# A change to a kernel

A Trainium2 kernel in raw Bass. Each change is traced through the code before it is run; then its result is given, and at the end why.

## The inputs

The reference program's inputs, by name, type and shape:

~~~text
x: float32 [16, 64, 256]
ctx_2048: float32 [16, 64, 256]
g_xattn: float32 [1]
g_ffn: float32 [1]
L0_xattn_ln_w: float32 [256]
L0_xattn_ln_b: float32 [256]
L0_xattn_wq: float32 [2048, 256]
L0_xattn_wq_scale: float32 []
L0_xattn_q_in_scale: float32 [256]
L0_xattn_wqx: float32 [2048, 256]
L0_xattn_wqx_scale: float32 []
L0_xattn_qx_in_scale: float32 [256]
L0_xattn_wk: float32 [1024, 256]
L0_xattn_wk_scale: float32 []
L0_xattn_k_in_scale: float32 [256]
L0_xattn_wv: float32 [1024, 256]
L0_xattn_wv_scale: float32 []
L0_xattn_v_in_scale: float32 [256]
L0_xattn_w_kv_x: float32 [2048, 256]
L0_xattn_qln_w: float32 [128]
L0_xattn_qln_b: float32 [128]
L0_xattn_kln_w: float32 [128]
L0_xattn_kln_b: float32 [128]
L0_xattn_qxln_w: float32 [128]
L0_xattn_qxln_b: float32 [128]
L0_xattn_kxln_w: float32 [128]
L0_xattn_kxln_b: float32 [128]
L0_xattn_wproj: float32 [256, 4096]
L0_xattn_proj_w_scale: float32 []
L0_xattn_proj_in_scale: float32 []
L0_xattn_proj_smooth: float32 [4096]
L0_ffn_router_w: float32 [16, 256]
L0_ffn_router_bias: float32 [16]
L0_ffn_Wu: float32 [16, 256, 128]
L0_ffn_Wg: float32 [16, 256, 128]
L0_ffn_Wd: float32 [16, 128, 256]
L0_ffn_Su: float32 [1, 256, 256]
L0_ffn_Sg: float32 [1, 256, 256]
L0_ffn_Sd: float32 [1, 256, 256]
~~~

## The kernel

This version passes the check below. Parts that the changes do not touch are left out, as marked.

~~~python
from contextlib import ExitStack
import numpy as np
import concourse.bass as bass
from concourse import mybir
F32 = mybir.dt.float32
F16 = mybir.dt.float16
BF16 = mybir.dt.bfloat16
U16 = mybir.dt.uint16
U32 = mybir.dt.uint32
ALU = mybir.AluOpType
ACT = mybir.ActivationFunctionType
AX = mybir.AxisListType
P = 128
NB, S, H = 16, 64, 256
TOK = NB * S
NT = TOK // P
HC = H // P
D = 128
NH, G = 16, 8
NE, TOPK, FE = 16, 2, 128
NSH = 2
NX = NE + NSH
EPS = 1e-5
FP8_MAX = 448.0
SCORE_SCALE = 1.0 / float(np.sqrt(D))
WKV_SCALE = 64.0
NROWV = 2 * NE + 8 + 2
CAP = TOK
SLOTS = NE * CAP
NBLK = 32
ROW = H + 1
WE = 3 * H
GROUPS = [(0, 7), (7, 8)]
ROWG = [(0, 6), (6, 7), (7, 8)]
FIRST = 6
NUNIT = NT + NBLK // 2
COL = {}
# ... lines 38 to 44 left out
NCOL = _n
BANKS = [("k", 0), ("q", 0), ("q", 1), ("v", 0),
# ... lines 47 to 49 left out
XORDER = ("k", "q", "v", "qx")
FOLDS = [(kind, b, c) for group in (BANKS[0:4], BANKS[4:8], BANKS[8:12], BANKS[12:16])
         for kind, b in group for c in range(2)]
NFOLD = len(FOLDS) // 4
ON_PE = [0]
for _kind, _b, _c in FOLDS:
    ON_PE.append(ON_PE[-1] + (_kind != "vx"))
def ge(eng, sem, value):
    if isinstance(value, int) and value <= 0:
        return
    eng.wait_ge(sem, value)
def live(n, back):
    return not isinstance(n, int) or 0 <= n - back < 4 * NT
def shared_tile(u):
    return u if u < FIRST else u - NBLK // 2 if u >= FIRST + NBLK // 2 else None
def run_steps(eng, step, between={}):
    for c in range(4):
        step(0, c)
    between.get(4, lambda: None)()
    with eng.Fori(1, NT - 1) as t:
        for c in range(4):
            step(t, c)
    for n in range(4 * (NT - 1), 4 * NT):
        between.get(n, lambda: None)()
        step(n // 4, n % 4)
def build(nc, x, cols, rowc, ident, cen, tri, slot, ctxT, wkvN, wqN, wkN, wvN, wqxN, wpT, rwT, wffn, out):
    ctx = ExitStack()
    with ctx:
        def sb(name, shape, dt):
            return ctx.enter_context(nc.sbuf_tensor(name, shape, dt))
        def bank(name):
            return ctx.enter_context(nc.psum_tensor(name, [P, 512], F32))
        def sem(name):
            return ctx.enter_context(nc.semaphore(name))
        NU = 4
        NHT = NT // 2
        XW = 4 * HC * P
# ... lines 87 to 102 left out
        NW = {"k": G * D, "q": NH * D, "v": G * D, "qx": NH * D}
# ... lines 104 to 145 left out
        NLH = 12
# ... lines 147 to 167 left out
        def carve(n):
            at[0] += n
            assert at[0] <= 22528
            return room[:, at[0] - n:at[0]]
# ... lines 172 to 174 left out
        zrow = [zrow_first, zrow_late]
# ... lines 176 to 178 left out
        zb = [carve(2 * ROW).rearrange("p (b r) -> p b r", b=2) for _ in range(3)]
# ... lines 180 to 211 left out
        bbase = sb("bbase", [P, 2], U32)
        bslot = sb("bslot", [P, NBLK], U32)
        zbuf = nc.dram_tensor("zbuf", [SLOTS + P, ROW], F32).ap()
        ybuf = nc.dram_tensor("ybuf", [TOPK * TOK, H], F32).ap()
        def fold_bank(j):
            if j >= NFOLD or j in (4, 5):
                return pv_ps[j % 2]
            return (headT_ps, probT_ps)[j % 2]
        def next_folds(n, i):
            if not isinstance(n, int) or n >= 3:
                return range(0)
            return range(NFOLD * (n + 1) + 2 * i, NFOLD * (n + 1) + 2 * i + 2)
        def fold_source(j):
            kind, b, c = FOLDS[j]
            o = slice(512 * b, 512 * b + 512)
            if kind == "vx":
                return vx_st[:, c, o], WKV_SCALE, [w[:, c, G * D + 512 * b:G * D + 512 * b + 512] for w in (wkvh, wkvl)]
            if kind == "kx":
                return fold_bank(j)[:, :], WKV_SCALE, [w[:, c, o] for w in (wkvh, wkvl)]
            return fold_bank(j)[:, :], col("in_" + kind, c), [w[kind][:, c, o] for w in (whi, wlo)]
        def col(name, c=0):
            a = COL[name][0] + c
            return colv[:, a:a + 1]
# ... lines 235 to 247 left out
        fill_done = sem("fill_done")
# ... lines 249 to 300 left out
        z_evac = sem("z_evac")
        logit_done = sem("logit_done")
        rows_done = sem("rows_done")
        rstat_done = sem("rstat_done")
        scale_done = sem("scale_done")
        twin_done = sem("twin_done")
        index_done = sem("index_done")
        rexp_in = sem("rexp_in")
# ... lines 309 to 311 left out
        pos_done = sem("pos_done")
        scattered = sem("scattered")
        table_done = sem("table_done")
        zb_ld = [sem(f"zb_ld{i}") for i in range(3)]
        idx_done = sem("idx_done")
        zbT_done = sem("zbT_done")
# ... lines 318 to 333 left out
        ZBANKS = [(proj_ps[0], 0, 2), (proj_ps[1], 2, 4), (proj_ps[0], 4, 6), (proj_ps[0], 6, 7), (out_ps, 7, 8)]
        def row_of(t, k):
            first = GROUPS[0][1]
            return zrow[0][:, t, k, :] if t < first else zrow[1][:, t - first, k, :]
        block = ctx.enter_context(nc.Block())
        @block.sync
        def _(sp):
# ... lines 341 to 350 left out
            sp.wait_ge(fill_ready, 1)
            sp.dma_start(zbuf.rearrange("(r p) w -> p r w", p=P),
                         fill[:, :].unsqueeze(1).to_broadcast([P, SLOTS // P + 1, ROW])).then_inc(fill_done, 16)
            sp.wait_ge(proj_done, 4 * NU * NT)
            for i in range(5):
                part = slice(0, NSH * WE) if i == 0 else slice((4 * i - 2) * WE, (4 * i + 2) * WE)
                sp.dma_start(wall[:, part], wffn[:, part]).then_inc(ld_we[i], 16)
            sp.wait_ge(table_done, 1)
            base = [sp.value_load(bbase[j:j + 1, 0:1], min_val=0, max_val=SLOTS) for j in range(2)]
            sp.wait_ge(fill_done, 16)
            sp.wait_ge(scattered, 16 * NT * TOPK)
            for s in range(NBLK // 2):
                if s >= 3:
                    sp.wait_ge(zbT_done, s - 2)
                    sp.wait_ge(idx_done, s - 2)
                for b in range(2):
                    sp.dma_start(zb[s % 3][:, b, :], zbuf[bass.ds(base[b], P), :]).then_inc(zb_ld[s % 3], 16)
                base = [sp.value_load(bbase[j:j + 1, 0:1], min_val=0, max_val=SLOTS)
                        for j in range(2 * s + 2, min(2 * s + 4, NBLK))]
            for i in range(3):
                sp.wait_ge(y_out[i], 32 * len(range(i, NBLK // 2, 3)))
            yrows = ybuf.rearrange("(k t p) d -> t p k d", k=TOPK, t=NT)
            for t in range(NT):
                sp.dma_start(yg[:, t, :, :], yrows[t]).then_inc(yg_ld[t], 16)
            for t in range(NT):
                sp.wait_ge(y_ready, t + 1)
                sp.dma_start(out[t * P:(t + 1) * P, :], xs[:, t * H:(t + 1) * H]).then_inc(stored, 16)
            sp.wait_ge(stored, 16 * NT)
        @block.gpsimd
        def _(gp):
            for k, w in (("k", wkN), ("q", wqN), ("v", wvN), ("qx", wqxN)):
                gp.dma_start(wraw[k].rearrange("p h i -> p (h i)"), w).then_inc(ld_w[k], 16)
            def load_output_weights():
                gp.wait_ge(ld_wkv, 16)
                gp.dma_start(wp[:, :, :], wpT.rearrange("(h p) o -> p h o", p=P)).then_inc(ld_wp, 16)
            def inputs_over_scale(T):
                gp.wait_ge(xT_evac, 4)
                ge(gp, xgrid_done, T)
                gp.tensor_tensor(xin[:, :].rearrange("p (j c t) -> p j c t", j=4, c=HC),
                                 xT[:, :, bass.ds(T * P, P)].unsqueeze(1).to_broadcast([P, 4, HC, P]),
                                 sinv[:, :].rearrange("p (j c) -> p j c", j=4).unsqueeze(3)
                                 .to_broadcast([P, 4, HC, P]), ALU.mult).then_inc(xin_done, 1)
# ... lines 393 to 399 left out
            def chained(sem, ins, count):
                ins.then_inc(sem, 1)
                gp.wait_ge(sem, count)
            xin16 = xin[:, :].bitcast(F16)
            def inputs_round(T):
                gp.wait_ge(xmag_done, T + 1)
                gp.tensor_tensor(xin16, xin[:, :], xm[:, :], ALU.add).then_inc(xbig_done, 1)
                gp.wait_ge(xbig_done, T + 1)
                gp.tensor_tensor(xq[:, bass.ds(T * XW, XW)], xin16, xm[:, :], ALU.subtract).then_inc(xgrid_done, 1)
            def variance(n, x):
                gp.wait_ge(bn_done, n + 1)
                ge(gp, coef_done, n)
                gp.tensor_tensor(va[:, :], st[:, :, 2], epsc[:, x, :], ALU.add).then_inc(var_done, 1)
                gp.wait_ge(var_done, n + 1)
                gp.tensor_tensor(vw[:, :], va[:, :], newt[:, 0, :], ALU.mult).then_inc(achain, 1)
            def coefficients(n):
                gp.wait_ge(achain, n + 1)
                gp.wait_ge(root_done, n + 1)
                chained(nchain, gp.tensor_tensor(nw[:, 0, :], vw[:, :], r0[:, :], ALU.mult), 3 * n + 1)
                chained(nchain, gp.tensor_tensor(nw[:, 1, :], nw[:, 0, :], r0[:, :], ALU.mult), 3 * n + 2)
                chained(nchain, gp.tensor_tensor(nw[:, 0, :], nw[:, 1, :], newt[:, 1, :], ALU.add), 3 * n + 3)
                ge(gp, norm0_done, n)
                ge(gp, norm1_done, n)
                ge(gp, norm2_done, n)
                gp.tensor_tensor(cw[:, :], nw[:, 0, :], r0[:, :], ALU.mult).then_inc(coef_done, 1)
            def norm_bank(n, c, i):
                r = raw[c % 2][i].rearrange("p (h d) -> p h d", d=D)
                gp.wait_ge(coef_done, n + 1)
                gp.tensor_tensor(r, r, cw[:, 4 * i:4 * i + 4].unsqueeze(2).to_broadcast([P, 4, D]), ALU.mult)\
                  .then_inc((norm0_done, norm1_done, norm2_done)[i], 1)
            def normalise(w, s):
                gp.wait_ge(rinv_done, w + 1)
                ge(gp, probT_done, w - 1)
                gp.tensor_tensor(probn[s].rearrange("p (g t) -> p g t", t=S),
                                 prob[s].rearrange("p (g t) -> p g t", t=S),
                                 rinv[:, s, :].unsqueeze(2).to_broadcast([P, 8, S]),
                                 ALU.mult).then_inc(probn_done, 1)
            def step(t, c):
                n = NU * t + c
                proj, attend = live(n, 0), live(n, 2)
                if attend:
                    normalise(n - 2, c % 2)
                if proj:
                    variance(n, c // 2)
                    coefficients(n)
                    norm_bank(n, c, 1)
                    norm_bank(n, c, 2)
                if c == 0 and live(n, -NU):
                    inputs_over_scale(t + 1)
                if c == 2 and live(n, -NU):
                    inputs_round(t + 1)
                if isinstance(n, int) and n == 0:
                    load_output_weights()
            def twin_rows(g):
                gp.wait_ge(rows_done, GROUPS[g][1])
                gp.tensor_copy(zrow[g][:, :, 1, 0:H], zrow[g][:, :, 0, 0:H]).then_inc(twin_done, 1)
            def scatter(g):
                gp.wait_ge(fill_done, 16)
                gp.wait_ge(index_done, g + 1)
                gp.wait_ge(twin_done, g + 1)
                gp.wait_ge(pos_done, g + 1)
                for t in range(*GROUPS[g]):
                    for k in range(TOPK):
                        gp.indirect_dma_start(zbuf, bass.IndirectOffsetOnAxis(pos[:, t, k:k + 1], 0),
                                              row_of(t, k), None).then_inc(scattered, 16)
            last = NU * NT
            run_steps(gp, step)
            normalise(last - 2, 0)
            twin_rows(0)
            normalise(last - 1, 1)
            scatter(0)
            scatter(1)
            def index_rows(s):
                gp.wait_ge(zb_ld[s % 3], 32 * (s // 3 + 1))
                for b in range(2):
                    ins = gp.tensor_copy(bslot[:, 2 * s + b:2 * s + b + 1], zb[s % 3][:, b, H:ROW].bitcast(U32))
                ins.then_inc(idx_done, 1)
            for s in range(3):
                index_rows(s)
            for s in range(NBLK // 2):
                gp.wait_ge(out_done, FIRST + s + 1)
                gp.wait_ge(idx_done, s + 1)
                for b in range(2):
                    gp.indirect_dma_start(ybuf, bass.IndirectOffsetOnAxis(bslot[:, 2 * s + b:2 * s + b + 1], 0),
                                          yb[s % 3][:, b, :], None, bounds_check=TOPK * TOK - 1,
                                          oob_is_err=False).then_inc(y_out[s % 3], 16)
                if s + 3 < NBLK // 2:
                    index_rows(s + 3)
        @block.scalar
        def _(act):
# ... lines 490 to 500 left out
            def root(n, src, mid, dst):
                act.wait_ge(ln_in, n + 1)
                act.activation(mid, src, ACT.Ln).then_inc(ln_mid, 1)
                act.wait_ge(ln_mid, n + 1)
                act.activation(dst, mid, ACT.Exp, scale=-0.5).then_inc(ln_root, 1)
            act.wait_ge(ld_small, 32)
            act.activation(cenb[:, :], cenf[:, :], ACT.Copy)
            act.activation(idb0[:, :], idf[:, :], ACT.Copy).then_inc(cen_done, 1)
            act.wait_ge(prep_done, 1)
            root(0, tw[:, 0, :], tw[:, 1, :], tw[:, 2, :])
            root(1, tw[:, 0, :], tw[:, 1, :], tw[:, 2, :])
            def fold_high(j):
                if FOLDS[j][0] == "vx":
                    act.wait_ge(ld_wkv, 16)
                else:
                    act.wait_ge(fold_done, ON_PE[j + 1])
                src, scale, (dst, _) = fold_source(j)
                act.activation(dst, src, ACT.Copy, scale=scale).then_inc(fold_hi, 1)
            for j in range(2):
                fold_high(j)
# ... lines 521 to 527 left out
            def evacuate(n, c, i):
                act.wait_ge(proj_done, 4 * n + i + 1)
                ge(act, headT_done, 3 * (n - 2) + i + 1)
                act.activation(raw[c % 2][i], proj_ps[i % 2][:, :], ACT.Copy).then_inc(proj_evac, 1)
            def values_out(t, c):
                n = NU * t + c
                act.wait_ge(proj_done, 4 * n + 4)
                ge(act, pv_done, n - 3)
                scale = col("s_v") if c < 2 else 1.0 / WKV_SCALE
                act.activation(vv[:, c, :], proj_ps[1][:, :], ACT.Copy, scale=scale).then_inc(v_full, 1)
            def roots(n):
                act.wait_ge(var_done, n + 1)
                act.activation(vl[:, :], va[:, :], ACT.Ln).then_inc(log_done, 1)
                act.wait_ge(log_done, n + 1)
                act.activation(r0[:, :], vl[:, :], ACT.Exp, scale=-0.5).then_inc(root_done, 1)
            def norm_bank0(n, c):
                act.wait_ge(coef_done, n + 1)
                for h in range(4):
                    r = raw[c % 2][0][:, h * D:(h + 1) * D]
                    ins = act.activation(r, r, ACT.Copy, scale=cw[:, h:h + 1])
                ins.then_inc(norm0_done, 1)
            def heads_out(n, c, i):
                kind, b = BANKS[4 * c + i]
                act.wait_ge(headT_done, 3 * n + i + 1)
                ge(act, score_done, n - 1)
                if isinstance(n, int) and n == 0 and i == 0:
                    act.wait_ge(fold_done, 2 * NFOLD)
                if kind in ("q", "qx"):
                    dst = qT[:, c % 2, 4 * (b % 2):4 * (b % 2) + 4, :]
                else:
                    dst = kT[:, c % 2, :, :]
                ps = (headT_ps, score_ps, headT_ps)[i]
                act.activation(dst, ps[:, :].rearrange("p (h t) -> p h t", h=4), ACT.Identity,
                               scale=col(kind + "w"), bias=col(kind + "b")).then_inc(headT_evac, 1)
            def expo(w, s):
                act.wait_ge(sub_done, w + 1)
                act.activation(prob[s], prob[s], ACT.Exp, scale=SCORE_SCALE).then_inc(exp_done, 1)
            def prob_copy(w, s):
                act.wait_ge(probT_done, w + 1)
                ge(act, pv_done, w - 1)
                act.activation(probT[s], probT_ps[:, :], ACT.Copy).then_inc(prob_out, 1)
            def step(t, c):
                n, before = NU * t + c, (c - 1) % NU
# ... lines 571 to 575 left out
                if live(n, 3):
                    prob_copy(n - 3, (c - 3) % 2)
                if heads:
                    norm_bank0(n - 1, before)
# ... lines 580 to 599 left out
                if proj:
                    roots(n)
            def z_out(i):
                ps, t0, t1 = ZBANKS[i]
                act.wait_ge(z_done, i + 1)
                act.activation(zT[:, :, t0 * P:t1 * P].rearrange("p c (t o) -> p c t o", o=P),
                               ps[:, 0:(t1 - t0) * HC * P].rearrange("p (t c o) -> p c t o", c=HC, o=P),
                               ACT.Copy).then_inc(z_evac, 1)
            def router_exp(g):
                act.wait_ge(rexp_in, g + 1)
                r = slice(*GROUPS[g])
                act.activation(expd[:, r, :], expd[:, r, :], ACT.Exp).then_inc(rexp_done, 1)
            def row_root(g):
                r = slice(*ROWG[g])
                root(2 + g, tw[:, 0, r], tw[:, 1, r], tw[:, 2, r])
            def rows_out(t):
                act.wait_ge(scale_done, 1 if t < ROWG[0][1] else 2)
                act.activation(row_of(t, 0)[:, 0:H], xs[:, t * H:(t + 1) * H], ACT.Identity, scale=tw[:, 2, t:t + 1],
                               bias=tn[:, 1, t:t + 1]).then_inc(rows_done, 1)
            def late_twins():
                act.wait_ge(rows_done, NT)
                act.activation(zrow[1][:, :, 1, 0:H], zrow[1][:, :, 0, 0:H], ACT.Copy).then_inc(twin_done, 1)
            def unit_silu(u):
                act.wait_ge(up_done, u + 1)
                ge(act, hid_done, u - 1)
                act.activation(sil[u % 2].rearrange("p (b f) -> p b f", b=2),
                               up_ps[u % 2][:, :].rearrange("p (b m f) -> p b m f", b=2, m=2)[:, :, 0, :],
                               ACT.Silu).then_inc(silu_done, 1)
            def block_rows(s):
                act.wait_ge(zbT_done, s + 1)
                ge(act, up_done, FIRST + s - 1)
                act.activation(zTb[s % 2].rearrange("p b c t -> p (b c t)"), zbT_ps[s % 2][:, :],
                               ACT.Copy).then_inc(zbT_evac, 1)
            def block_weights(s):
                base = [NSH * WE + act.value_load(bbase[j:j + 1, 1:2], min_val=0, max_val=(NE - 1) * WE)
                        for j in range(2 * s, 2 * s + 2)]
                ge(act, up_done, FIRST + s - 1)
                for b in range(2):
                    ins = act.activation(wup[s % 2][:, b, :], wall[:, bass.ds(base[b], 2 * H)], ACT.Copy)
                ins.then_inc(we_done, 1)
            last = NU * NT
            run_steps(act, step, {last - 3: lambda: row_root(0),
                                  last - 1: lambda: [rows_out(t) for t in range(0, 3)]})
            for t in range(3, 6):
                rows_out(t)
            z_out(0)
            prob_copy(last - 3, 1)
            norm_bank0(last - 1, 3)
            z_out(1)
            row_root(1)
            expo(last - 2, 0)
            rows_out(6)
            z_out(2)
            for i in range(3):
                heads_out(last - 1, 3, i)
            z_out(3)
            prob_copy(last - 2, 0)
            expo(last - 1, 1)
            act.preload_act_table_set("silu_and_others")
            unit_silu(0)
            unit_silu(1)
            prob_copy(last - 1, 1)
            act.preload_act_table_set("natural_log_exp_and_others")
            row_root(2)
            act.preload_act_table_set("silu_and_others")
            z_out(4)
            late_twins()
            for u in range(2, FIRST):
                unit_silu(u)
            act.wait_ge(table_done, 1)
            for i in range(1, 5):
                act.wait_ge(ld_we[i], 16)
            for i in range(2):
                block_weights(i)
                block_rows(i)
            for u in range(FIRST, NUNIT):
                unit_silu(u)
                if u - FIRST + 2 < NBLK // 2:
                    block_weights(u - FIRST + 2)
                    block_rows(u - FIRST + 2)
            act.preload_act_table_set("natural_log_exp_and_others")
            router_exp(0)
            router_exp(1)
        @block.tensor
        def _(pe):
            def fold(j):
# ... lines 686 to 688 left out
                if j == 4:
                    pe.wait_ge(xT_evac, 4)
                ge(pe, fold_lo, j - 3 if 6 <= j < 10 else 0 if j in (4, 5) else j - 1)
                pe.wait_ge(ld_wkv if kind == "kx" else ld_w[kind], 16)
                m = cenf if kind == "kx" else idb0 if kind == "v" else cenb
                for h in range(4):
                    mm = pe.matmul(fold_bank(j)[:, h * D:(h + 1) * D],
# ... lines 696 to 709 left out
            def project(t, c, i):
                kind, b = BANKS[4 * c + i]
                n = NU * t + c
                if i == 1:
                    ge(pe, v_full, n)
                else:
                    ge(pe, proj_evac, 3 * n + (0, 0, 1, 2)[i])
                ps = proj_ps[i % 2][:, :]
# ... lines 718 to 721 left out
                if kind in ("kx", "vx"):
                    if first:
                        pe.wait_ge(ctx_ready, 1)
                    o = (G * D if kind == "vx" else 0) + 512 * b
                    for a, w in ((ctxh, wkvh), (ctxh, wkvl), (ctxl, wkvh)):
                        for ch in range(HC):
                            lhs = a[:, ch, bass.ds(t * P, P)]
                            mm = pe.matmul(ps, lhs, w[:, ch, o:o + 512], start=(k == 0), stop=(k == 5))
                            k += 1
# ... lines 731 to 740 left out
            def head_transposes(n, c, i):
                pe.wait_ge((norm0_done, norm1_done, norm2_done)[i], n + 1)
                if i == 1:
                    ge(pe, sub_done, n)
                else:
                    ge(pe, headT_evac, 3 * n + (0, 0, 1)[i])
                ps = (headT_ps, score_ps, headT_ps)[i]
                for h in range(4):
                    if i > 0:
                        dst = ps[:, :].rearrange("p (g b h s) -> p g b h s", g=2, b=2, h=2)\
                            [:, h // 2, :, h % 2, :]
                    else:
                        dst = ps[:, h * P:(h + 1) * P]
                    mm = pe.transpose(dst, raw[c % 2][i][:, h * D:(h + 1) * D], idf[:, :])
                mm.then_inc(headT_done, 1)
            def scores(w, s):
                pe.wait_ge(headT_evac, 3 * w + 3)
                ge(pe, sub_done, w)
                for g in range(4):
                    for b in range(2):
                        mm = pe.matmul(score_ps[:, (2 * g + b) * S:(2 * g + b + 1) * S], qT[:, s, 2 * g + b, :],
                                       kT[:, s, g, b * S:(b + 1) * S], start=True, stop=True)
                mm.then_inc(score_done, 1)
            def prob_transposes(w, s):
                pe.wait_ge(probn_done, w + 1)
                ge(pe, prob_out, w)
                for g in range(4):
                    mm = pe.transpose(probT_ps[:, g * P:(g + 1) * P], probn[s][:, g * P:(g + 1) * P], idf[:, :])
                mm.then_inc(probT_done, 1)
            def values(w, u):
                pe.wait_ge(prob_out, w + 1)
                pe.wait_ge(v_full, w + 1)
                if isinstance(w, int) and w == 0:
                    pe.wait_ge(fold_lo, 4 * NFOLD)
                ge(pe, y_done, w)
                pT = probT[u % 2]
                for g in range(4):
                    for b in range(2):
                        rows = slice(b * S, (b + 1) * S)
                        mm = pe.matmul(pv_ps[b][:, g * P:(g + 1) * P], vv[rows, u, g * D:(g + 1) * D],
                                       pT[rows, g * P:(g + 1) * P], start=True, stop=True)
                mm.then_inc(pv_done, 1)
            def output(w, u, tile):
                pe.wait_ge(catq_done, w + 1)
                if u == 0:
                    ge(pe, res_done, tile)
                for h in range(8):
                    mm = pe.matmul(out_ps[:, 0:H], catq[u % 2][:, h * P:(h + 1) * P], wp[:, 8 * u + h, :],
                                   start=(u == 0 and h == 0), stop=(u == NU - 1 and h == 7))
                mm.then_inc(op_done, 1)
            def z_transposes(i):
                ps, t0, t1 = ZBANKS[i]
                pe.wait_ge(rows_done, t1)
                if i == 0:
                    pe.wait_ge(proj_evac, 3 * NU * NT)
                    pe.wait_ge(v_full, NU * NT)
                elif i == 4:
                    pe.wait_ge(res_done, NT)
                else:
                    ge(pe, z_evac, (0, 0, 1, 3)[i])
                for t in range(t0, t1):
                    for c in range(HC):
                        o = ((t - t0) * HC + c) * P
                        mm = pe.transpose(ps[:, o:o + P], row_of(t, 0)[:, c * P:c * P + P], idf[:, :])
                mm.then_inc(z_done, 1)
            def router(t0, t1):
                pe.wait_ge(z_evac, {0: 3, 6: 4, 7: 5}[t0])
                if t0 == 0:
                    pe.wait_ge(ld_route, 64)
                if t0 == 7:
                    pe.wait_ge(pos_done, 1)
                for t in range(t0, t1):
                    for c in range(HC):
                        mm = pe.matmul(route_ps[:, t, :], zT[:, c, t * P:(t + 1) * P],
                                       rws[:, c, :], start=(c == 0), stop=(c == HC - 1))
                if t0 > 0:
                    mm.then_inc(logit_done, 1)
            def ranks(g):
                pe.wait_ge(mask_done, g + 1)
                t0, t1 = GROUPS[g]
                pe.matmul(route_ps[:, t0:t1, :], trih[:, :], chosen[:, t0:t1, :], start=True, stop=False,
                          skip_group_check=True)
                for t in range(t1 - 1):
                    j = max(t + 1, t0)
                    mm = pe.matmul(route_ps[:, j:t1, :], oneh[:, :],
                                   chosen[:, t:t + 1, :].to_broadcast([P, t1 - j, NE]), start=False, stop=False,
                                   skip_group_check=True)
                if t1 == NT:
                    for t in range(NT):
                        mm = pe.matmul(count_ps, oneh[:, :], chosen[:, t, :], start=False, stop=(t == NT - 1),
                                       skip_group_check=True)
                mm.then_inc(rank_done, 1)
            def step(t, c):
# ... lines 834 to 839 left out
                if live(n, 3):
                    prob_transposes(n - 3, (c - 3) % 2)
                if attend:
                    scores(n - 2, c % 2)
# ... lines 844 to 847 left out
                if live(n, 3):
                    values(n - 3, (c - 3) % NU)
                if live(n, 4) and proj:
                    output(n - 4, c, t - 1)
# ... lines 852 to 872 left out
            def unit_up(u, z, w):
                ge(pe, hid_done, u - 1)
                for b in range(2):
                    for m in range(2):
                        o = (2 * b + m) * P
                        for c in range(HC):
                            mm = pe.matmul(up_ps[u % 2][:, o:o + P], w(b, c, m), z(b, c),
                                           start=(c == 0), stop=(c == HC - 1))
                mm.then_inc(up_done, 1)
            def unit_down(u, base):
                pe.wait_ge(hid_done, u + 1)
                ge(pe, out_done, u - 1)
                if u == 1:
                    pe.wait_ge(y_done, NU * NT)
                for b in range(2):
                    h = hid[u % 2][:, b * P:(b + 1) * P]
                    if shared_tile(u) is not None:
                        mm = pe.matmul(down_ps[u % 2][:, 0:H], h, wall[:, base[b] + 2 * H:base[b] + 3 * H],
                                       start=(b == 0), stop=(b == 1))
                    else:
                        mm = pe.matmul(down_ps[u % 2][:, b * H:(b + 1) * H], h, wall[:, bass.ds(base[b] + 2 * H, H)],
                                       start=True, stop=True)
                mm.then_inc(down_done, 1)
            shared = [b * WE for b in range(NSH)]
            def shared_up(u):
                t = shared_tile(u)
                if u == 0:
                    pe.wait_ge(ld_we[0], 16)
                    pe.wait_ge(z_evac, 4)
                if u == 1:
                    pe.wait_ge(headT_evac, 3 * NU * NT)
                if t == 7:
                    pe.wait_ge(z_evac, 5)
                unit_up(u, lambda b, c: zT[:, c, t * P:(t + 1) * P],
                        lambda b, c, m: wall[:, b * WE + (2 * c + m) * P:b * WE + (2 * c + m + 1) * P])
            def block_transposes(s):
                pe.wait_ge(zb_ld[s % 3], 32 * (s // 3 + 1))
                ge(pe, zbT_evac, s - 1)
                if s == 0:
                    pe.wait_ge(z_evac, 5)
                for b in range(2):
                    for c in range(HC):
                        mm = pe.transpose(zbT_ps[s % 2][:, (2 * b + c) * P:(2 * b + c + 1) * P],
                                          zb[s % 3][:, b, c * P:(c + 1) * P], idf[:, :])
                mm.then_inc(zbT_done, 1)
            def offsets(s):
                return [NSH * WE + pe.value_load(bbase[j:j + 1, 1:2], min_val=0, max_val=(NE - 1) * WE)
                        for j in range(2 * s, 2 * s + 2)]
            def block_up(u):
                s = u - FIRST
                pe.wait_ge(zbT_evac, s + 1)
                pe.wait_ge(we_done, s + 1)
                unit_up(u, lambda b, c: zTb[s % 2][:, b, c, :],
                        lambda b, c, m: wup[s % 2][:, b, (2 * c + m) * P:(2 * c + m + 1) * P])
            last = NU * NT
            run_steps(pe, step)
            z_transposes(0)
            z_transposes(1)
            prob_transposes(last - 3, 1)
            scores(last - 2, 0)
            values(last - 3, 1)
            z_transposes(2)
            head_transposes(last - 1, 3, 0)
            output(last - 4, 0, NT - 1)
            head_transposes(last - 1, 3, 1)
            head_transposes(last - 1, 3, 2)
            z_transposes(3)
            router(0, 6)
            prob_transposes(last - 2, 0)
            scores(last - 1, 1)
            router(6, 7)
            values(last - 2, 2)
            output(last - 3, 1, NT - 1)
            shared_up(0)
            shared_up(1)
            ranks(0)
            prob_transposes(last - 1, 1)
            values(last - 1, 3)
            output(last - 2, 2, NT - 1)
            output(last - 1, 3, NT - 1)
            unit_down(0, shared)
            shared_up(2)
            z_transposes(4)
            unit_down(1, shared)
            router(7, 8)
            shared_up(3)
            ranks(1)
            unit_down(2, shared)
            for u in range(4, FIRST):
                shared_up(u)
                unit_down(u - 1, shared)
            pe.wait_ge(table_done, 1)
            bases = {FIRST: offsets(0)}
# ... lines 966 to 984 left out
        def _(ve):
            links = [0]
            def link(ins):
                links[0] += 1
                ins.then_inc(dchain, 1)
                ve.wait_ge(dchain, links[0])
            def newton(r, v, a, b):
                link(ve.tensor_tensor(a, v, r, ALU.mult))
                link(ve.tensor_tensor(b, a, r, ALU.mult))
                link(ve.tensor_scalar(a, b, -0.5, 1.5, ALU.mult, ALU.add))
                link(ve.tensor_tensor(r, r, a, ALU.mult))
            def row_stats(t0, t1, loads=None):
                for t in range(t0, t1):
                    if loads and t % NHT == 0:
                        ve.wait_ge(loads[t // NHT], 16)
                    ins = ve.bn_stats(tst[:, t, :], xs[:, t * H:(t + 1) * H])
                link(ins)
                for t in range(t0, t1):
                    ins = ve.bn_aggr(tmv[:, t, :], tst[:, t, :])
                link(ins)
# ... lines 1005 to 1043 left out
            def fold_low(j):
                ve.wait_ge(fold_hi, j + 1)
                src, scale, (high, low) = fold_source(j)
                ve.scalar_tensor_tensor(low, src, scale, high, ALU.mult, ALU.subtract).then_inc(fold_lo, 1)
# ... lines 1048 to 1063 left out
            def inputs_magnitude(T):
                ve.wait_ge(xin_done, T + 1)
                ve.tensor_scalar(xin[:, :], xin[:, :], FP8_MAX, -FP8_MAX, ALU.min, ALU.max).then_inc(xclip_done, 1)
                ve.wait_ge(xclip_done, T + 1)
                ve.tensor_scalar(xm[:, :].bitcast(U16), xin[:, :].bitcast(U16), 0x7FFF, None,
                                 ALU.bitwise_and).then_inc(xabs_done, 1)
                ve.wait_ge(xabs_done, T + 1)
                ve.tensor_scalar(xm[:, :], xm[:, :].bitcast(BF16), 128.0, 3.0, ALU.mult, ALU.max).then_inc(xmag_done, 1)
# ... lines 1072 to 1083 left out
            def stats(n, c, i):
                ve.wait_ge(proj_evac, 3 * n + i + 1)
                for h in range(0, 4, 2):
                    ins = ve.bn_stats(st[:, 4 * i + h:4 * i + h + 2, :].rearrange("p h s -> p (h s)"),
                                      raw[c % 2][i][:, h * D:(h + 2) * D].rearrange("p (h d) -> p d h", d=D))
                if i == 2:
                    ins.then_inc(bn_done, 1)
            def softmax_in(w, s):
                s3 = score_ps[:, :].rearrange("p (g t) -> p g t", t=S)
                ve.wait_ge(score_done, w + 1)
                ve.tensor_reduce(mx[:, :], s3, AX.X, ALU.max).then_inc(max_done, 1)
                ve.wait_ge(max_done, w + 1)
                ge(ve, probn_done, w - 1)
                ve.tensor_tensor(prob[s].rearrange("p (g t) -> p g t", t=S), s3,
                                 mx[:, :].unsqueeze(2).to_broadcast([P, 8, S]),
                                 ALU.subtract).then_inc(sub_done, 1)
            def softmax_sum(w, s):
                ve.wait_ge(exp_done, w + 1)
                ve.tensor_reduce(sm[:, :], prob[s].rearrange("p (g t) -> p g t", t=S), AX.X,
                                 ALU.add).then_inc(sum_done, 1)
                ve.wait_ge(sum_done, w + 1)
                ve.reciprocal(rinv[:, s, :], sm[:, :]).then_inc(rinv_done, 1)
            def over_smooth(w, u):
                ve.wait_ge(pv_done, w + 1)
                y3 = yv[:, :].rearrange("p (h t) -> p h t", t=P)
                for b in range(2):
                    ins = ve.tensor_tensor(y3[:, :, b * S:(b + 1) * S],
                                           pv_ps[b][:, :].rearrange("p (h t) -> p h t", t=S),
                                           smi[:, 8 * u:8 * u + 8].unsqueeze(2).to_broadcast([P, 8, S]),
                                           ALU.mult)
                ins.then_inc(y_done, 1)
            def quantise(w, u):
                ve.wait_ge(y_done, w + 1)
                to_grid(yv[:, :], catq[u % 2], (clip_done, abs_done, mag_done, big_done, catq_done), w,
                        lambda: ge(ve, op_done, w - 1))
            def residual(t):
                ve.wait_ge(op_done, NU * (t + 1))
                xt = xs[:, bass.ds(t * H, H)]
                ve.scalar_tensor_tensor(xt, out_ps[:, 0:H], gate[:, 2:3], xt, ALU.mult, ALU.add)\
                  .then_inc(res_done, 1)
                ve.wait_ge(res_done, t + 1)
                ve.bn_stats(tst[:, bass.ds(t, 1), :].rearrange("p a b -> p (a b)"), xt).then_inc(rstat_done, 1)
            def step(t, c):
                n, before = NU * t + c, (c - 1) % NU
# ... lines 1128 to 1157 left out
            def route_constants():
                ve.wait_ge(ld_route, 64)
                ve.tensor_copy(trih[:, :], trif[:, :])
                ve.tensor_scalar(fill[:, H:ROW].bitcast(U32), slots[:, 0:1], float(TOPK * TOK), None,
                                 ALU.add).then_inc(fill_ready, 1)
                link(ve.tensor_tensor(upto[:, :, :], iota.unsqueeze(1).to_broadcast([P, NE, NE]),
                                      iota.unsqueeze(2).to_broadcast([P, NE, NE]), ALU.is_le))
            def rows_in(g):
                t0, t1 = ROWG[g]
                ve.wait_ge(rstat_done, t1)
                for t in range(t0, t1):
                    ins = ve.bn_aggr(tmv[:, t, :], tst[:, t, :])
                link(ins)
                ve.tensor_scalar(tw[:, 0, t0:t1], var[:, t0:t1], EPS, None, ALU.add).then_inc(ln_in, 1)
            def rows_scale(g):
                r = slice(*ROWG[g])
                ve.wait_ge(ln_root, 3 + g)
                newton(tw[:, 2, r], tw[:, 0, r], tw[:, 4, r], tw[:, 5, r])
                ve.scalar_tensor_tensor(tn[:, 1, r], mean[:, r], -1.0, tw[:, 2, r], ALU.mult, ALU.mult)\
                  .then_inc(scale_done, 1)
            def index_words(g):
                t0, t1 = GROUPS[g]
                ve.tensor_copy(zrow[g][:, :, :, H:ROW].bitcast(U32),
                               slots[:, TOPK * t0:TOPK * t1].rearrange("p (t k a) -> p t k a", k=TOPK, a=1))\
                  .then_inc(index_done, 1)
            def late_rows():
                ve.wait_ge(scale_done, 3)
                for t in range(*GROUPS[1]):
                    ve.tensor_scalar(row_of(t, 0)[:, 0:H], xs[:, t * H:(t + 1) * H],
                                     tw[:, 2, t:t + 1], tn[:, 1, t:t + 1], ALU.mult, ALU.add).then_inc(rows_done, 1)
            def over_experts(a, g):
                return a.unsqueeze(2).to_broadcast([P, GROUPS[g][1] - GROUPS[g][0], NE])
            def route_top(g):
                t0, t1 = GROUPS[g]
                r, wide = slice(t0, t1), [P, t1 - t0, TOPK, NE]
                ve.wait_ge(logit_done, g + 1)
                link(ve.tensor_copy(logits[:, r, :], route_ps[:, r, :]))
                link(ve.tensor_tensor(biased[:, r, :], logits[:, r, :],
                                      rowv[:, 0:NE].unsqueeze(1).to_broadcast([P, t1 - t0, NE]), ALU.add))
                for t in range(t0, t1):
                    ins = ve.max(m8[:, t, :], biased[:, t, :])
                link(ins)
                for t in range(t0, t1):
                    ins = ve.max_index(i8[:, t, :], m8[:, t, :], biased[:, t, :])
                link(ins)
                link(ve.tensor_copy(i8f[:, r, :], i8[:, r, :]))
                link(ve.tensor_tensor(onehot[:, r, :, :], iota.unsqueeze(1).unsqueeze(1).to_broadcast(wide),
                                      i8f[:, r, 0:TOPK].unsqueeze(3).to_broadcast(wide), ALU.is_equal))
                ve.tensor_tensor(chosen[:, r, :], onehot[:, r, 0, :], onehot[:, r, 1, :], ALU.add).then_inc(mask_done, 1)
            def route_shift(g):
                r = slice(*GROUPS[g])
                link(ve.tensor_reduce(rmax[:, r], logits[:, r, :], AX.X, ALU.max))
                ve.tensor_tensor(expd[:, r, :], logits[:, r, :], over_experts(rmax[:, r], g), ALU.subtract)\
                  .then_inc(rexp_in, 1)
            def route_weights(g):
                t0, t1 = GROUPS[g]
                r, wide = slice(t0, t1), [P, t1 - t0, TOPK, NE]
                ve.wait_ge(rexp_done, g + 1)
                link(ve.tensor_tensor(picked[:, r, :, :], onehot[:, r, :, :],
                                      expd[:, r, :].unsqueeze(2).to_broadcast(wide), ALU.mult))
                link(ve.tensor_reduce(etop[:, r, :], picked[:, r, :, :], AX.X, ALU.add))
                link(ve.tensor_reduce(rsum[:, r], etop[:, r, :], AX.X, ALU.add))
                link(ve.reciprocal(rsum[:, r], rsum[:, r]))
                link(ve.scalar_tensor_tensor(coef[:, r, :], etop[:, r, :], gate[:, 1:2],
                                             rsum[:, r].unsqueeze(2).to_broadcast([P, t1 - t0, TOPK]),
                                             ALU.mult, ALU.mult))
            def route_pos(g):
                t0, t1 = GROUPS[g]
                r, wide = slice(t0, t1), [P, t1 - t0, TOPK, NE]
                ve.wait_ge(rank_done, g + 1)
                link(ve.tensor_tensor(picked[:, r, :, :], onehot[:, r, :, :],
                                      route_ps[:, r, :].unsqueeze(2).to_broadcast(wide), ALU.mult))
                link(ve.tensor_reduce(rank[:, r, :], picked[:, r, :, :], AX.X, ALU.add))
                if t1 == NT:
                    link(ve.tensor_copy(count[:, :], count_ps))
                ve.scalar_tensor_tensor(pos[:, r, :], i8f[:, r, 0:TOPK], float(CAP),
                                        rank[:, r, :], ALU.mult, ALU.add).then_inc(pos_done, 1)
            def block_table():
# ... lines 1236 to 1245 left out
                link(ve.scalar_tensor_tensor(bnum[:, 3:4], bnum[:, 0:1], float(CAP), bnum[:, 2:3], ALU.mult, ALU.add))
                ve.tensor_scalar(bbase[:, 1:2], bnum[:, 0:1], float(NE - 1), float(WE), ALU.min, ALU.mult)
                ve.tensor_scalar(bbase[:, 0:1], bnum[:, 3:4], float(SLOTS), None, ALU.min).then_inc(table_done, 1)
            def unit_hidden(u):
                m = up_ps[u % 2][:, :].rearrange("p (b m f) -> p b m f", b=2, m=2)
                q, h = [a[u % 2].rearrange("p (b f) -> p b f", b=2) for a in (sil, hid)]
                ve.wait_ge(silu_done, u + 1)
                ge(ve, down_done, u - 1)
                ve.tensor_tensor(h, m[:, :, 1, :], q, ALU.mult).then_inc(hid_done, 1)
            def unit_out(u):
                ve.wait_ge(down_done, u + 1)
                t = shared_tile(u)
                if t is not None:
                    xt = xs[:, t * H:(t + 1) * H]
                    ve.scalar_tensor_tensor(xt, down_ps[u % 2][:, 0:H], gate[:, 1:2], xt, ALU.mult, ALU.add)\
                      .then_inc(out_done, 1)
                    return
                s = u - FIRST
                if s >= 3:
                    ve.wait_ge(y_out[s % 3], 32 * (s // 3))
                ve.tensor_copy(yb[s % 3].rearrange("p b d -> p (b d)"), down_ps[u % 2][:, :]).then_inc(out_done, 1)
            last = NU * NT
            run_steps(ve, step, {
                NU: route_constants,
                last - 4: lambda: rows_in(0),
                last - 2: lambda: [rows_scale(0), index_words(0)]})
            rows_in(1)
            softmax_in(last - 2, 0)
            rows_scale(1)
            softmax_sum(last - 2, 0)
            over_smooth(last - 3, 1)
            quantise(last - 3, 1)
            softmax_in(last - 1, 1)
            route_top(0)
            softmax_sum(last - 1, 1)
            route_pos(0)
            over_smooth(last - 2, 2)
            quantise(last - 2, 2)
            over_smooth(last - 1, 3)
            quantise(last - 1, 3)
            unit_hidden(0)
            unit_hidden(1)
            residual(NT - 1)
            rows_in(2)
            rows_scale(2)
            late_rows()
            index_words(1)
            unit_out(0)
            unit_hidden(2)
            route_top(1)
            unit_out(1)
            route_pos(1)
# ... lines 1298 to 1318 left out
            for t in range(NT):
                xt = xs[:, t * H:(t + 1) * H]
                ve.wait_ge(yg_ld[t], 16)
                for k in range(TOPK):
                    ins = ve.scalar_tensor_tensor(xt, yg[:, t, k, :], coef[:, t, k:k + 1], xt, ALU.mult, ALU.add)
                    if k == 0:
                        link(ins)
                ins.then_inc(y_ready, 1)
def kernel(**inputs):
# ... lines 1328 to 1332 left out
    def per_row(a):
        return np.ascontiguousarray(a.reshape(-1, P).T)
    def by_head(w):
        return w.reshape(-1, D, H).transpose(1, 0, 2).reshape(D, -1)
    def by_chunk(w):
        return w.reshape(HC, P, -1).transpose(1, 0, 2).reshape(P, -1)
    def everywhere(a):
        return np.broadcast_to(a.reshape(1, 1), (P, 1))
# ... lines 1341 to 1351 left out
    def experts(we, ws):
        a = np.concatenate([ws[0].reshape(H, NSH, FE).transpose(1, 0, 2), we], axis=0)
        return a.reshape(NX, HC, P, FE).transpose(0, 2, 1, 3)
# ... lines 1355 to 1368 left out
    for name, a in arrays.items():
        a = np.ascontiguousarray(a)
        feed["in_" + name] = a
        args.append(nc.dram_tensor("in_" + name, a.shape, mybir.dt.from_np(a.dtype), kind="ExternalInput").ap())
    args.append(nc.dram_tensor("out_y", (TOK, H), F32, kind="ExternalOutput").ap())
# ... lines 1374 to 1377 left out
~~~

## The check

Each version is built for the chip and then run in the instruction-level simulator with its race detector on. The run must end, and the outputs must be finite and agree with the reference within bounds. A version can fail by a data race, a semaphore race, a deadlock, NaN or inf, wrong values, a read of memory that it has not written, or a refusal by the build. The simulator fills memory that was never written with NaN and refuses most reads of bytes that still belong to an earlier tile.

## Change 1, to the kernel above

~~~diff
--- before.py
+++ after.py
@@ -363,7 +363,7 @@
                 if s >= 3:
                     sp.wait_ge(zbT_done, s - 2)
                     sp.wait_ge(idx_done, s - 2)
-                for b in range(2):
+                for b in range(1 if s == 0 else 2):
                     sp.dma_start(zb[s % 3][:, b, :], zbuf[bass.ds(base[b], P), :]).then_inc(zb_ld[s % 3], 16)
                 base = [sp.value_load(bbase[j:j + 1, 0:1], min_val=0, max_val=SLOTS)
                         for j in range(2 * s + 2, min(2 * s + 4, NBLK))]
@@ -450,9 +450,6 @@
                     inputs_round(t + 1)
                 if isinstance(n, int) and n == 0:
                     load_output_weights()
-            def twin_rows(g):
-                gp.wait_ge(rows_done, GROUPS[g][1])
-                gp.tensor_copy(zrow[g][:, :, 1, 0:H], zrow[g][:, :, 0, 0:H]).then_inc(twin_done, 1)
             def scatter(g):
                 gp.wait_ge(fill_done, 16)
                 gp.wait_ge(index_done, g + 1)
@@ -465,7 +462,6 @@
             last = NU * NT
             run_steps(gp, step)
             normalise(last - 2, 0)
-            twin_rows(0)
             normalise(last - 1, 1)
             scatter(0)
             scatter(1)
@@ -616,9 +612,9 @@
                 act.wait_ge(scale_done, 1 if t < ROWG[0][1] else 2)
                 act.activation(row_of(t, 0)[:, 0:H], xs[:, t * H:(t + 1) * H], ACT.Identity, scale=tw[:, 2, t:t + 1],
                                bias=tn[:, 1, t:t + 1]).then_inc(rows_done, 1)
-            def late_twins():
-                act.wait_ge(rows_done, NT)
-                act.activation(zrow[1][:, :, 1, 0:H], zrow[1][:, :, 0, 0:H], ACT.Copy).then_inc(twin_done, 1)
+            def twin_rows(g):
+                act.wait_ge(rows_done, GROUPS[g][1])
+                act.activation(zrow[g][:, :, 1, 0:H], zrow[g][:, :, 0, 0:H], ACT.Copy).then_inc(twin_done, 1)
             def unit_silu(u):
                 act.wait_ge(up_done, u + 1)
                 ge(act, hid_done, u - 1)
@@ -640,10 +636,10 @@
             last = NU * NT
             run_steps(act, step, {last - 3: lambda: row_root(0),
                                   last - 1: lambda: [rows_out(t) for t in range(0, 3)]})
+            z_out(0)
+            prob_copy(last - 3, 1)
             for t in range(3, 6):
                 rows_out(t)
-            z_out(0)
-            prob_copy(last - 3, 1)
             norm_bank0(last - 1, 3)
             z_out(1)
             row_root(1)
@@ -653,20 +649,25 @@
             for i in range(3):
                 heads_out(last - 1, 3, i)
             z_out(3)
+            twin_rows(0)
             prob_copy(last - 2, 0)
             expo(last - 1, 1)
             act.preload_act_table_set("silu_and_others")
+            prob_copy(last - 1, 1)
             unit_silu(0)
             unit_silu(1)
-            prob_copy(last - 1, 1)
             act.preload_act_table_set("natural_log_exp_and_others")
             row_root(2)
             act.preload_act_table_set("silu_and_others")
             z_out(4)
-            late_twins()
+            twin_rows(1)
             for u in range(2, FIRST):
                 unit_silu(u)
             act.wait_ge(table_done, 1)
+            second = act.value_load(bbase[1:2, 0:1], min_val=0, max_val=SLOTS)
+            act.wait_ge(fill_done, 16)
+            act.wait_ge(scattered, 16 * NT * TOPK)
+            act.dma_start(zb[0][:, 1, :], zbuf[bass.ds(second, P), :]).then_inc(zb_ld[0], 16)
             for i in range(1, 5):
                 act.wait_ge(ld_we[i], 16)
             for i in range(2):
@@ -804,17 +805,16 @@
                         mm = pe.transpose(ps[:, o:o + P], row_of(t, 0)[:, c * P:c * P + P], idf[:, :])
                 mm.then_inc(z_done, 1)
             def router(t0, t1):
-                pe.wait_ge(z_evac, {0: 3, 6: 4, 7: 5}[t0])
+                pe.wait_ge(z_evac, 4 if t0 == 0 else 5)
                 if t0 == 0:
                     pe.wait_ge(ld_route, 64)
-                if t0 == 7:
+                else:
                     pe.wait_ge(pos_done, 1)
                 for t in range(t0, t1):
                     for c in range(HC):
                         mm = pe.matmul(route_ps[:, t, :], zT[:, c, t * P:(t + 1) * P],
                                        rws[:, c, :], start=(c == 0), stop=(c == HC - 1))
-                if t0 > 0:
-                    mm.then_inc(logit_done, 1)
+                mm.then_inc(logit_done, 1)
             def ranks(g):
                 pe.wait_ge(mask_done, g + 1)
                 t0, t1 = GROUPS[g]
@@ -927,9 +927,9 @@
             last = NU * NT
             run_steps(pe, step)
             z_transposes(0)
-            z_transposes(1)
             prob_transposes(last - 3, 1)
             scores(last - 2, 0)
+            z_transposes(1)
             values(last - 3, 1)
             z_transposes(2)
             head_transposes(last - 1, 3, 0)
@@ -937,17 +937,16 @@
             head_transposes(last - 1, 3, 1)
             head_transposes(last - 1, 3, 2)
             z_transposes(3)
-            router(0, 6)
             prob_transposes(last - 2, 0)
             scores(last - 1, 1)
-            router(6, 7)
+            router(0, 7)
             values(last - 2, 2)
             output(last - 3, 1, NT - 1)
+            prob_transposes(last - 1, 1)
             shared_up(0)
+            ranks(0)
+            values(last - 1, 3)
             shared_up(1)
-            ranks(0)
-            prob_transposes(last - 1, 1)
-            values(last - 1, 3)
             output(last - 2, 2, NT - 1)
             output(last - 1, 3, NT - 1)
             unit_down(0, shared)
@@ -1276,10 +1275,10 @@
             over_smooth(last - 3, 1)
             quantise(last - 3, 1)
             softmax_in(last - 1, 1)
+            softmax_sum(last - 1, 1)
             route_top(0)
-            softmax_sum(last - 1, 1)
+            over_smooth(last - 2, 2)
             route_pos(0)
-            over_smooth(last - 2, 2)
             quantise(last - 2, 2)
             over_smooth(last - 1, 3)
             quantise(last - 1, 3)
~~~

### Trace

1. The diff in order.
 - SP: for `s == 0` only one load into `zb[0]` (b = 0).
 - GpSimd: `twin_rows` and its call go.
 - ACT: `late_twins` becomes `twin_rows(g)`, touching `zrow[g]`, `rows_done`, `twin_done`.
 - ACT tail: `z_out(0)` and `prob_copy(last - 3, 1)` move ahead of `rows_out(3..5)`; `twin_rows(0)` follows `z_out(3)`; `prob_copy(last - 1, 1)` precedes `unit_silu(0)`; a `value_load`, two waits and a DMA into `zb[0][:, 1, :]` are added.
 - PE: `router` waits and its `logit_done` increment change; `z_transposes(1)`, `router`, `prob_transposes(last - 1, 1)`, `ranks(0)`, `shared_up(1)` move.
 - VectorE: `softmax_sum(last - 1, 1)` and `over_smooth(last - 2, 2)` move up.

2. The split load: bytes. SP still loads b = 0 at `base[0]`; ACT loads b = 1 at `second`, from `bbase[1:2, 0:1]`, the word SP read as `base[1]`. ACT waits `table_done` first, and that increment sits on the write of column 0. The offset bound is SLOTS and `zbuf` has SLOTS + P rows, so P rows fit. An ACT-issued DMA is HWDGE like SP's, and this is a plain fp32 copy. Both halves of `zb[0]` have a writer.

3. Can a wait on `zb_ld[0]` be met by the wrong increments? For s = 0 the increments are 16 (SP) and 16 (ACT). `index_rows(0)` and `block_transposes(0)` wait for 32. The next 32 come from SP at s = 3, after `zbT_done >= 1` and `idx_done >= 1`; each follows one of the two waits. So 32 needs exactly both first loads. The Trainium skill's DMA page warns of two DMAs in flight sharing a semaphore when a wait is for less than all of them; here the wait is for the whole sum. At s = 3 the wait is for 64, all four loads. The s = 3 overwrite of half 1 is ordered after the ACT load by the same chain. For s = 1 and 2 nothing changes.

4. Is the ACT load ordered after the scatters and the fill? `act.wait_ge(fill_done, 16)` and `act.wait_ge(scattered, 16 * NT * TOPK)` = 256, the total of 8 × 2 scatters. SP's guard is the same. `zb` is carved from `room`, whose earlier tenants are partly unprinted. SP's additional `proj_done` wait at 128 has an ACT counterpart: `values_out` waits `4 * n + 4`, which is 128 for n = 31, and `table_done` covers VectorE's routing. No missing order appears here.

5. Can the new ACT waits hang? Scatter(1) needs `index_done` 2, `twin_done` 2 and `pos_done` 2. `twin_rows(1)` is earlier on ACT; `pos_done` 2 follows `ranks(1)`, which precedes PE's wait on `table_done`. ACT has already waited for `table_done`. No scatter needs an ACT instruction behind the wait. The body of `block_table` is partly left out, but its increment is printed.

6. Twins. `twin_rows(0)` waits `rows_done >= 7`. ACT supplies tiles 0..6 through `rows_out`, all issued before it. The eighth comes from VectorE `late_rows`, behind `scale_done` 3, hence behind `row_root(2)`, later on ACT; so 7 means tiles 0..6. `twin_rows(1)` waits for 8. `twin_done` gets 1 then 2 from one engine in order, matching `g + 1`.
 Removing the GpSimd function also removes GpSimd's own `rows_done` wait. Does scatter(0) still see the k = 0 rows? ACT waits `rows_done`, copies, then increments `twin_done`, and scatter waits on that, so both rows are covered. The copy is SBUF to SBUF through ACT. `index_done` still guards column H.

7. ACT and PE around z_out(0). `z_transposes(0)` needs `rows_done` 2; rows 0..2 are issued before ACT's step 31, so z_out(0) can finish. `prob_copy(29)` needs `probT_done` 30; PE now issues `prob_transposes(29)` before `z_transposes(1)`. The latter needs `rows_done` 4, met by `rows_out(3)` after that copy. Had `z_transposes(1)` stayed ahead, PE would wait for row 3 while ACT waited for PE; the move avoids it. `values(29)` needs `prob_out` 30, already issued. `z_transposes(2)` needs 6 rows and `z_evac` 1; rows 3..5 and z_out(0) precede. Then `norm_bank0(31)`, z_out(1), `row_root(1)`, `expo(30)`: `ln_in` 4 comes from `rows_in(1)` and `sub_done` 31 from `softmax_in(30)`, after scores(30). `rows_out(6)` needs `scale_done` 2, from `rows_scale(1)` after that root. `z_transposes(3)` needs 7 rows and `z_evac` 3. All advance.

8. Router. `router(0, 7)` waits `z_evac` 4, which covers bank entries 0..3, tiles 0..6, plus `ld_route` 64. `router(7, 8)` waits `z_evac` 5 and `pos_done` 1, as before. `logit_done` becomes 1 then 2, matching `g + 1` in `route_top`. Its start flags per tile are unchanged, and `ranks(0)` waits `mask_done` 1, after VectorE has read the logits; `route_pos(0)` waits `rank_done` 1. PE therefore does not overlap VectorE's reads in that bank.

9. The last window. VectorE: softmax_in(31), softmax_sum(31), route_top(0), over_smooth(30), route_pos(0), quantise(30), over_smooth(31). PE: transposes(30), scores(31), router, values(30), output(29), transposes(31), shared_up(0), ranks(0), values(31), shared_up(1), outputs.
 softmax_sum(31) needs `expo(31)`, behind `prob_copy(30)`, whose transposes precede scores(31). values(30) needs `prob_out` 31: that copy. over_smooth(30) needs `pv_done` 31, met. transposes(31) needs `probn_done` 32 from GpSimd `normalise(31)`, needing `rinv_done` 32 from softmax_sum(31), issued before route_top. values(31) needs `prob_out` 32 and `y_done` 31; `prob_copy(31)` now precedes `unit_silu(0)`, and over_smooth(30) precedes route_pos(0). unit_silu(1) waits `up_done` 2, and shared_up(1) waits on nothing behind it. Is there a cycle? None found.

10. PSUM reuse. The aliases of `up_ps`, `down_ps` and `route_ps` are left out. shared_up(0) keeps `z_evac` 4, shared_up(1) keeps `headT_evac` 96; both run later relative to attention work than before. unit_down(0) still follows output(31), and unit_down(1) still waits `y_done` 32. `prob_transposes(31)` waits `prob_out` 31. The moved z_transposes(1) targets `proj_ps[1]`, whose evacuation `z_transposes(0)` had already waited for through `v_full` 32.

11. Table sets. `prob_copy(31)` is a Copy, run under the silu set; the skill's ScalarE page lists copy among the functions every set carries. Ln and Exp still follow their own preload.

12. The riskiest new access is ACT's load of `zb[0][:, 1, :]` sharing `zb_ld[0]` with SP. The wait for `32 * (s // 3 + 1)` together with SP's `zbT_done` and `idx_done` waits before s = 3 closes it. No fault follows from the printed lines; the residual risk lies in unprinted aliases and in how strictly the checker treats one semaphore fed from two queues. A pass is the forecast.

Verdict before the run: it passes the check (chance of passing: 88 in 100).

### Result

The version passed the check. It also gave the right result on a Trainium2 chip.

## Why change 1 passed

A near version deadlocked:

~~~text
DeadlockException: Deadlock detected!
simulate(): machine quiescent with 12 timeline(s) still parked — deadlock:
  Core 0: PE waits for ACT, ACT waits for PE.
  The program has branches, so an instruction said to be still to come may never run.
  Core 0: PE is stuck at I-3821 (EventSemaphore, just before kernel.py:781): prob_out (Sem161) is 31 and must be >= 32. ACT I-1820 (Activation, kernel.py:564) would add 1, but comes 2 instructions after I-1817, where ACT is stuck.
[cut]
~~~

From that version to this one:

~~~diff
--- before.py
+++ after.py
@@ -654,7 +654,7 @@
             expo(last - 1, 1)
             act.preload_act_table_set("silu_and_others")
+            prob_copy(last - 1, 1)
             unit_silu(0)
             unit_silu(1)
-            prob_copy(last - 1, 1)
             act.preload_act_table_set("natural_log_exp_and_others")
             row_root(2)
~~~

The version holds because ACT's order agrees with PE's new order. PE now issues `prob_transposes(last - 1, 1)`, `shared_up(0)`, `ranks(0)`, `values(last - 1, 3)` and only then `shared_up(1)`. `values` for w = 31 waits `prob_out` ≥ 32, which only `prob_copy(last - 1, 1)` completes. `unit_silu(1)` waits `up_done` ≥ 2, which `shared_up(1)` supplies.

The near version kept `prob_copy(last - 1, 1)` behind `unit_silu(1)`. PE then waited for the copy, while ACT waited for an increment queued behind PE's wait. The message gives both sides: PE has `prob_out` at 31 and needs 32, and ACT I-1820, which would add 1, comes 2 instructions after I-1817, where ACT is stuck. It does not name I-1817's semaphore; likely this is `unit_silu(1)` on `up_done`, since `shared_up(0)` had already been issued ahead of PE's wait.

Moving the copy ahead of `unit_silu(0)` breaks the cycle: its needs, `probT_done` 32 and `pv_done` 30, come from PE work ahead of `values`. In the kernel before the change, the late copy was safe because `shared_up(1)` stood before `values(last - 1, 3)`. The rule comes from the code's waits and the message.

The trace in hindsight. The forecast was right. Step 9 decided it: it placed `prob_copy(31)` ahead of `unit_silu(0)`, noted that values(31) needs `prob_out` 32, and noted that shared_up(1) comes after values(31). Step 12 named the shared `zb_ld[0]` load as the riskiest access; the near run shows that the copy's place was the tighter point, though step 9 had closed it.

The pass settles, for the checker, step 12's doubt about one semaphore fed from two queues. Steps 4 and 10 left partly open the tenants of `room` and the PSUM aliases, whose lines are left out; the simulator reported no fault there, and the chip run gave a right result.

To carry over. When two work items swap places on one in-order engine's queue, check the queue of the engine that exchanges semaphores with it: each item that the other engine must finish before a wait must not stand behind one that needs work issued after that wait.
